# A change to a kernel

A Trainium2 kernel in raw Bass. Each change is traced through the code before it is run; then its result is given, and at the end why.

## The inputs

From the reference program:

~~~python
kernel_name = 'mk_conv_preact_d2_conv_nhwc768_r2_94e408'
~~~

The reference program's inputs, by name, type and shape:

~~~text
x: float32 [4, 32, 32, 384]
L0_conv_in_proj_w: float32 [384, 384]
L0_conv_conv_w: float32 [192, 1, 3, 3]
L0_conv_conv_b: float32 [192]
L0_conv_x_proj_w: float32 [4, 56, 192]
L0_conv_dt_projs_w: float32 [4, 192, 24]
L0_conv_dt_projs_b: float32 [4, 192]
L0_conv_A_logs: float32 [768, 16]
L0_conv_Ds: float32 [768]
L0_conv_out_norm_g: float32 [192]
L0_conv_out_norm_b: float32 [192]
L0_conv_out_proj_w: float32 [384, 192]
L1_conv_w_qkv: float32 [384, 1152]
L1_conv_b_qkv: float32 [1152]
L1_conv_w_proj: float32 [384, 384]
L1_conv_b_proj: float32 [384]
L1_conv_rel_pos_h: float32 [95, 32]
L1_conv_rel_pos_w: float32 [95, 32]
~~~

## The kernel

This version passes the check below. Parts that the changes do not touch are left out, as marked.

~~~python
from contextlib import ExitStack
import concourse.bass as bass
from concourse import mybir
P = 128
B, IMG, C = 4, 32, 384
L = IMG * IMG
CT = C // P
HALF = L // 2
DI, NST, RANK, DIRS = 192, 16, 24, 4
SEQ = DIRS * DI // P
XT = 64
ITEMS = SEQ * NST
NH, HD = 12, 32
HG = P // HD
GROUPS = NH // HG
QB = L // P
STEPS = QB * HG
REL = 2 * IMG - 1
ATT_SCALE = float(HD) ** -0.5
GN_EPS = 1e-5
LN_EPS = 1e-5
SMALL = 2.0 ** -7
DT_AT, EXP_AT, LN_AT, SERIES_AT, SERIES_END_AT, THIRD_AT, PICK_AT, DELTA_AT, DU_AT = 6, 7, 9, 7, 8, 11, 9, 11, 13
C_LAG, ACC_LAG = 3, 5
A_LOG_MAX = 80.0
TILE_ORDER = [0, 3, 1, 4, 2, 5]
F32 = mybir.dt.float32
BF16 = mybir.dt.bfloat16
U8 = mybir.dt.uint8
ALU = mybir.AluOpType
ACT = mybir.ActivationFunctionType
AX_X = mybir.AxisListType.X
KEPT = {
    "group_mean": (3 * P, C), "ident": (P, P), "to_low": (P, P), "to_high": (P, P), "turn": (P, P),
    "chan_mean": (P, P), "head_rows": (NH, C), "rel_h": (P, REL * HG), "rel_w": (P, REL * HG),
}
SCAN_MATS = {"w_in": (3 * P, C), "w_xdbl": (3 * P, 2 * P), "w_dt": (P, SEQ * P)}
ATT_MATS = {"w_qkv": (3 * P, 3 * C), "cos": (P, L), "sin": (P, L)}
TAIL_MATS = {"w_out": (2 * P, C), "w_proj": (3 * P, C)}
COLS = {
    "conv_w": 2 * 9, "conv_b": 2, "dt_b": SEQ, "a_log": SEQ * NST, "skip": 2 * DIRS,
    "norm_g": 2, "norm_b": 2, "b_qkv": 9, "b_proj": 3,
}
class Signal:
    def __init__(self, sem, per_image, unit=1):
        self.sem, self.per_image, self.unit = sem, per_image, unit
    def after(self, b, n):
        return n * self.unit
def build(nc, x, mats, cols, sel_in, onehot, out):
    ctx = ExitStack()
    with ctx:
        def sb(name, shape, dt=F32):
            return ctx.enter_context(nc.sbuf_tensor(name, shape, dt))
        def signal(name, per_image, unit=1):
            return Signal(ctx.enter_context(nc.semaphore(name)), per_image, unit)
        X = sb("residual", [P, CT, L])
        XN = sb("normed", [P, CT, L])
        W = {}
        for name, (rows, width) in (KEPT | TAIL_MATS).items():
            W[name] = sb(name, [min(rows, P), max(rows // P, 1), width])
        COL = {name: sb(name, [P, width]) for name, width in COLS.items()}
        one = sb("one", [P, 1])
        eps = sb("eps", [P, 1])
        a_neg = sb("a_neg", [P, SEQ * NST])
        a_low = sb("a_low", [P, SEQ * NST])
        a_inf = sb("a_inf", [P, SEQ * NST])
        skip_sum = sb("skip_sum", [P, 2])
        bk_scaled = sb("bk_scaled", [P, GROUPS])
        bn = sb("bn", [P, CT, 2, 6])
        mv = sb("mv", [P, CT, 2])
        gs = sb("gs", [P, CT, 2])
        g_tmp = sb("g_tmp", [P, CT])
        g_rstd = sb("g_rstd", [P, CT])
        neg_max = sb("neg_max", [P, 4])
        row_sum = sb("row_sum", [P, QB, NH])
        M0 = -(-max(sum(max(rows // P, 1) * width for rows, width in ATT_MATS.values()),
                    sum(max(rows // P, 1) * width for rows, width in SCAN_MATS.values()) + 3 * NST * P // 2) // HALF)
        arena = sb("arena", [P, M0 * HALF + 34 * L])
        PS = ctx.enter_context(nc.psum_tensor("PS", [P, 8 * HALF], F32))
        def banks(k, n=2):
            return PS[:, k * HALF:(k + n) * HALF]
        PADDED = PS[:, 2 * HALF:2 * HALF + (IMG // 2 + 2) * IMG]
        def place_mats(which, at):
            for name, (rows, width) in which.items():
                k = max(rows // P, 1)
                W[name] = arena[:, at:at + k * width].rearrange("p (k c) -> p k c", k=k)
                at += k * width
            return at
        at = place_mats(SCAN_MATS, 0)
        SEL = arena[0:3 * 2 * NST, at:at + 3 * NST * P // 2].bitcast(BF16).rearrange("p (s c) -> p s c", c=P)
        place_mats(ATT_MATS, 0)
        def from_mats(k, n=1):
            o = M0 * HALF + k * L
            return arena[:, o:o + n * L].rearrange("p (n l) -> p n l", n=n)
        U, YSB, ZS, DTS = from_mats(0, 3), from_mats(3, 3), from_mats(6, 2), from_mats(8)[:, 0, :]
        BCS = from_mats(9, 2).rearrange("p n l -> p (n l)").bitcast(BF16).rearrange("p (g l) -> p g l", g=4)
        DELTA, DU = from_mats(11, 2), from_mats(13, 2)
        SE, SQ3, SR = [from_mats(15 + k)[:, 0, :] for k in range(3)]
        MASK = from_mats(18)[:, 0, 0:L // 4].bitcast(U8)
        R3, R_HC = 3, 4
        HS, DA, BSB, DBU, HC = (from_mats(19, 2), from_mats(21, 3), from_mats(24, R3), from_mats(27, R3),
                                from_mats(30, R_HC))
        CONV = from_mats(19, 2)
        BCP = from_mats(21, 2).rearrange("p n l -> p (n l)").bitcast(BF16)[:, 0:3 * L].rearrange(
            "p (a l) -> p a l", a=3)
        REST = from_mats(23, 2)
        YF, SQ, RSTD = from_mats(11, 2), from_mats(13, 2), from_mats(15)[:, 0, :]
        QX, KX = from_mats(19, HG), from_mats(23, HG)
        V = from_mats(0, 3).rearrange("p n l -> p (n l)").rearrange("p (t c) -> p t c", t=QB)
        OT = from_mats(3, 3)
        PR = from_mats(6, 2)
        QKC = from_mats(8, 3)
        RELC = from_mats(30, 4).rearrange("p (g a) l -> p g a l", g=2)
        PT = from_mats(11, 8).rearrange("p n l -> p (n l)").rearrange("p (s j t q) -> p s j t q", s=2, j=HG, t=QB)
        RAW = [from_mats(k)[:, 0, h * HALF:(h + 1) * HALF] for k in (27, 17) for h in range(2)]
        RT1, RT2 = [from_mats(28 + k)[:, 0, :].rearrange("p (s l) -> p s l", s=2) for k in range(2)]
        OUT = from_mats(27, 3)
        RT = from_mats(10)[:, 0, :]
        columns = signal("columns_loaded", 0, 16)
        consts = signal("consts_loaded", 0, 16)
        prep = signal("consts_prepared", 0)
        a_exp = ctx.enter_context(nc.semaphore("a_exp"))
        image_done = ctx.enter_context(nc.semaphore("image_done"))
        clearing = ctx.enter_context(nc.semaphore("clearing"))
        image_open = ctx.enter_context(nc.semaphore("image_open"))
# ... lines 126 to 130 left out
        out_stored = ctx.enter_context(nc.semaphore("out_stored"))
        conv_input_done = ctx.enter_context(nc.semaphore("conv_input_done"))
# ... lines 133 to 152 left out
        bcs_loaded = signal("bcs_loaded", 12, 16)
        bslot_full = signal("bslot_full", ITEMS + SEQ)
        bslot_free = signal("bslot_free", ITEMS + SEQ)
        cslot_full = signal("cslot_full", ITEMS)
        soft_e = signal("soft_e", SEQ)
# ... lines 158 to 166 left out
        scan_done = signal("scan_done", ITEMS)
        hc_ready = signal("hc_ready", ITEMS)
        acc_done = signal("acc_done", ITEMS)
        y_saved = signal("y_saved", 3)
# ... lines 171 to 208 left out
        def steps(eng, sig, b):
            count = [0]
            def link(ins):
                count[0] += 1
                ins.then_inc(sig.sem, 1)
                eng.wait_ge(sig.sem, sig.after(b, count[0]))
            return link
        per_image = range(x_loaded.sem.num, act_step.sem.num + 1)
        def leave_image(eng, b):
            eng.sem_inc(image_done, 1)
            eng.wait_ge(image_open, b + 1)
        PREPARED = [(0, "q"), (0, "k"), (1, "q"), (2, "q"), (1, "k"), (2, "k")]
        PLACE = {(0, "q"): 0, (0, "k"): 1, (1, "q"): 0, (2, "q"): 2, (1, "k"): 1, (2, "k"): 1}
        JOBS = [[(kind, n) for kind in ("proj", "turn", "rel") for n in range(4)],
# ... lines 223 to 226 left out
        START = [(m, ()) for m in range(5)] + [(5, (0,)), (6, ()), (7, (1,)), (8, (2,)), (9, (3,)), (10, (4,)),
                                               (11, (5,)), (None, (6, 7))]
        JOB_AT = [{2 + m * 7 // 5: m for m in range(len(JOBS[1]))}, {6 + 4 * m: m for m in range(len(JOBS[2]))}, {}]
        ROPE_FOR, REL_FOR = [4, 10, 12], [4, 12, 12]
        def job_bank(phase, m):
            return 7 if phase else 4 + m % 4
        def last_use(n):
            return n - 4 if n < 6 else n - 2
        LATE = [("sums", 0), ("norm", 0, 0), ("norm", 1, 0), ("sums", 1), ("norm", 0, 1), ("norm", 1, 1),
                ("next",), None, None, ("sums", 2), ("norm", 2, 0), ("proj", 0, 0), ("proj", 1, 0), ("proj", 2, 0)]
        LATE_AT = {2 * m + 2: job for m, job in enumerate(LATE) if job}
        def norm_count(g, h):
            return 2 * h + g + 1 if g < 2 else 5 + h
        N_COLUMNS = len(COLS) + 1
        LATER = [name for name in KEPT if name != "group_mean"]
        N_CONST = len(LATER) + len(TAIL_MATS)
        block = ctx.enter_context(nc.Block())
        @block.sync
        def _(sp):
            def load_mats(which, sig):
                for name in which:
                    rows = which[name][0]
                    at = W[name][:, :, :] if name in KEPT or name in TAIL_MATS else W[name]
                    sp.dma_start(at, mats[name].rearrange("(k p) c -> p k c", k=max(rows // P, 1))
                                 ).then_inc(sig.sem, 16)
            def load_scan(i, sig):
                sp.dma_start(XN[:, :, :], x[bass.ds(i, 1), :, :].rearrange("o (k p) l -> p (o k) l", p=P)
                             ).then_inc(sig.sem, 16)
                load_mats(SCAN_MATS, sig)
                sp.dma_start(SEL, sel_in).then_inc(sig.sem, 16)
# ... lines 257 to 265 left out
            with sp.Fori(0, B) as b:
# ... lines 267 to 269 left out
                for part, ready in enumerate((bc_hi, bc_mid, bc_split)):
                    sp.wait_ge(ready.sem, ready.after(b, 1))
                    for g in range(4):
                        sp.dma_start(BCS[32 * part:32 * part + 32, g, :], BCP[32 * g:32 * g + 32, part, :]
                                     ).then_inc(bcs_loaded.sem, 16)
                sp.wait_ge(acc_done.sem, acc_done.after(b, ITEMS))
                load_mats(ATT_MATS, att_loaded)
                for j in range(HG):
                    sp.dma_start(KX[HD:3 * HD, j, :], onehot).then_inc(onehot_loaded.sem, 16)
                def operands(g, j):
                    rows = slice(HD * j, HD * j + HD)
                    return [(QX[0:HD, j, :], QKC[rows, PLACE[g, "q"], :]),
                            (KX[0:HD, j, :], QKC[rows, PLACE[g, "k"], :]),
                            (QX[HD:2 * HD, j, :], RELC[j::HG, g // 2, 0, :]),
                            (QX[2 * HD:3 * HD, j, :], RELC[j::HG, g // 2, 1, :])]
# ... lines 285 to 308 left out
        def _(pe):
            pe.wait_ge(columns.sem, 16 * N_COLUMNS)
            def half_product(dst, h, pairs):
                for k, (lhs, rhs) in enumerate(pairs):
                    last = pe.matmul(dst, lhs, rhs(h), start=(k == 0), stop=(k == len(pairs) - 1))
                return last
            def product(dst, pairs):
                for h in range(2):
                    for k, (lhs, rhs) in enumerate(pairs):
                        last = pe.matmul(dst[:, h * HALF:(h + 1) * HALF], lhs, rhs(h),
                                         start=(k == 0), stop=(k == len(pairs) - 1))
                return last
            def flat(ap):
                return lambda h: ap[:, h * HALF:(h + 1) * HALF]
            def turned(ap):
                return lambda h: ap.rearrange("p (w h) -> p h w", h=IMG)[:, h * (IMG // 2):(h + 1) * (IMG // 2), :]
            def group_stats(ready, done, n, bank):
                pe.wait_ge(ready.sem, n)
                for m in range(CT):
                    near = [k for k in range(CT) if abs(k - m) <= 1]
                    for k in near:
                        last = pe.matmul(PS[:, bank * HALF + 2 * m:bank * HALF + 2 * m + 2],
                                         W["group_mean"][:, k, m * P:(m + 1) * P], mv[:, k, :],
                                         start=(k == near[0]), stop=(k == near[-1]), skip_group_check=True)
                last.then_inc(done.sem, 1)
            group_stats(first_gn[0], first_gn[1], 1, 7)
            pe.wait_ge(xn_first.sem, 1)
            pe.wait_ge(first_mats.sem, first_mats.after(0, len(SCAN_MATS) + 1))
            xn = [flat(XN[:, k, :]) for k in range(CT)]
            def conv_input():
                product(banks(4), [(W["w_in"][:, k, 0:P], xn[k]) for k in range(CT)]).then_inc(conv_input_done, 1)
            conv_input()
            with pe.Fori(0, B) as b:
                pe.wait_ge(pads_zero.sem, pads_zero.after(b, 1))
                for part, row, first_row, n_rows in ((0, 1, 0, 15), (0, 16, 15, 2), (1, 0, 15, 16), (1, 16, 31, 1)):
                    for k in range(CT):
                        last = pe.matmul(PADDED[XT * part:XT * part + XT, row * IMG:(row + n_rows) * IMG],
                                         W["w_in"][:, k, P:DI], XN[:, k, first_row * IMG:(first_row + n_rows) * IMG],
                                         start=(k == 0), stop=(k == CT - 1), skip_group_check=True)
                last.then_inc(xh_psum.sem, 1)
                for c0, rows, bank in ((DI, P, 0), (DI + P, XT, 6)):
                    last = product(banks(bank)[0:rows, :],
                                   [(W["w_in"][:, k, c0:c0 + rows], xn[k]) for k in range(CT)])
                last.then_inc(z_psum.sem, 1)
                def x_proj(which, k):
                    for h in range(2):
                        last = pe.matmul(banks(4 + 2 * which + h, 1), W["w_xdbl"][:, k, which * P:(which + 1) * P],
                                         U[:, k, h * HALF:(h + 1) * HALF], start=(k == 0), stop=(k == 2),
                                         skip_group_check=True)
                    return last
                slot = [0]
                def b_slot():
                    if slot[0]:
                        pe.wait_ge(bslot_free.sem, bslot_free.after(b, slot[0]))
                    slot[0] += 1
                def dt_product(s):
                    b_slot()
                    t = TILE_ORDER[s]
                    product(banks(0), [(W["w_dt"][:, 0, t * P:(t + 1) * P], flat(DTS))]
                            ).then_inc(bslot_full.sem, 1)
                def broadcast(dst, i, c):
                    s, n = divmod(i, NST)
                    t = TILE_ORDER[s]
                    return product(dst, [(SEL[:, (t % 3) * NST + n, :], flat(BCS[0:96, 2 * (t // 3) + c, :]))])
                def c_product(i):
                    if i >= 2:
                        pe.wait_ge(hc_ready.sem, hc_ready.after(b, i - 1))
                    broadcast(banks(2 + 2 * (i % 2)), i, 1).then_inc(cslot_full.sem, 1)
                def accumulate(i):
                    pe.wait_ge(hc_ready.sem, hc_ready.after(b, i + 1))
                    pair, k = divmod(i, 2 * NST)
                    if k == 0 and pair:
                        pe.wait_ge(y_saved.sem, y_saved.after(b, pair))
                    for h in range(2):
                        last = pe.matmul(banks(6)[:, h * HALF:(h + 1) * HALF], W["ident"][:, 0, :],
                                         HC[:, i % R_HC, h * HALF:(h + 1) * HALF],
                                         start=(k == 0), stop=(k == 2 * NST - 1), skip_group_check=True)
                    last.then_inc(acc_done.sem, 1)
                pe.wait_ge(z_read.sem, z_read.after(b, 1))
                pe.wait_ge(u_ready.sem, u_ready.after(b, 1))
                x_proj(0, 0)
                x_proj(1, 0)
                pe.wait_ge(u_ready.sem, u_ready.after(b, 2))
                x_proj(0, 1)
                x_proj(0, 2).then_inc(xdbl_psum.sem, 1)
                x_proj(1, 1)
# ... lines 395 to 398 left out
                pe.wait_ge(bcs_loaded.sem, bcs_loaded.after(b, 12))
                for i in range(ITEMS):
                    s, n = divmod(i, NST)
                    b_slot()
                    broadcast(banks(0), i, 0).then_inc(bslot_full.sem, 1)
                    if n == DT_AT and s < SEQ - 1:
                        dt_product(s + 1)
                    if i >= C_LAG:
                        c_product(i - C_LAG)
                    if i >= ACC_LAG:
                        accumulate(i - ACC_LAG)
                def bank(k, h):
                    return banks(2 * k + h, 1)
                low, high, idn = W["to_low"][:, 0, :], W["to_high"][:, 0, :], W["ident"][:, 0, :]
                def add_sums(dst, h, lhs, rhs, start=False, stop=False):
                    return pe.matmul(dst, lhs, rhs(h), start=start, stop=stop, skip_group_check=True)
                for i in range(ITEMS, ITEMS + ACC_LAG):
                    if i - C_LAG < ITEMS:
                        c_product(i - C_LAG)
                    accumulate(i - ACC_LAG)
                    if i == ITEMS:
                        pe.wait_ge(bslot_free.sem, bslot_free.after(b, ITEMS + SEQ))
                        for h in range(2):
                            add_sums(bank(0, h), h, idn, flat(YSB[:, 0, :]), start=True)
                    elif i == ITEMS + 1:
                        for h in range(2):
                            add_sums(bank(0, h), h, low, turned(YSB[:, 1, :]))
                    elif i == ITEMS + 2:
                        pe.wait_ge(hc_ready.sem, hc_ready.after(b, ITEMS - 1))
                        for h in range(2):
                            add_sums(bank(1, h)[0:XT, :], h, idn[:, 0:XT], flat(YSB[:, 1, :]), start=True)
                pe.wait_ge(y_saved.sem, y_saved.after(b, 3))
                for h in range(2):
                    add_sums(bank(0, h), h, high, turned(YSB[:, 2, :]), stop=True)
                    add_sums(bank(1, h)[0:XT, :], h, low[:, 0:XT], turned(YSB[:, 2, :]), stop=True
                             ).then_inc(y_psum.sem, 1)
                cm = W["chan_mean"][:, 0, :]
                for h in range(2):
                    pe.wait_ge(yf_ready.sem, yf_ready.after(b, h + 1))
                    half_product(bank(2, h), h, [(cm, flat(YF[:, 0, :])), (cm[0:XT, :], flat(YF[0:XT, 1, :]))]
                                 ).then_inc(mean_psum.sem, 1)
                for h in range(2):
                    pe.wait_ge(sq_ready.sem, sq_ready.after(b, h + 1))
                    half_product(bank(3, h), h, [(cm, flat(SQ[:, 0, :])), (cm[0:XT, :], flat(SQ[0:XT, 1, :]))]
                                 ).then_inc(var_psum.sem, 1)
                for h in range(2):
                    pe.wait_ge(yg_ready.sem, yg_ready.after(b, h + 1))
                    for m in range(CT):
                        last = half_product(bank(m, h), h, [
                            (W["w_out"][:, 0, m * P:(m + 1) * P], flat(YF[:, 0, :])),
                            (W["w_out"][0:XT, 1, m * P:(m + 1) * P], flat(YF[0:XT, 1, :]))])
                        last.then_inc(op_psum.sem, 1)
                group_stats(gn_stats, gn_psum, 1, 6)
                pe.wait_ge(xn_ready.sem, xn_ready.after(b, 1))
                pe.wait_ge(att_loaded.sem, att_loaded.after(b, len(ATT_MATS)))
                def value_product(t, k):
                    if t >= 4 and k == 0:
                        pe.wait_ge(v_saved.sem, v_saved.after(b, t - 3))
                    last = pe.matmul(banks(t % 4, 1)[:, 0:C], XN[:, k, t * P:(t + 1) * P],
                                     W["w_qkv"][:, k, 2 * C:3 * C], start=(k == 0), stop=(k == CT - 1))
                    if k == CT - 1:
                        last.then_inc(v_psum.sem, 1)
                job_saved = {"proj": raw_saved, "turn": sin_done, "rel": rel_saved}
                def job(phase, m, blocks=()):
                    kind, n = JOBS[phase][m]
                    between = [(t, k) for t in blocks for k in range(CT)]
                    if phase or m >= 4:
                        before, k = JOBS[0][m - 4] if phase == 0 else \
                            JOBS[phase][m - 1] if m else JOBS[phase - 1][-1]
                        pe.wait_ge(job_saved[before].sem, job_saved[before].after(b, k + 1))
                    dst = banks(job_bank(phase, m), 1)
                    if kind == "proj":
                        tensor, h = divmod(n, 2)
                        g, side = PREPARED[tensor]
                        c0 = "qk".index(side) * C + g * P
                        if n == 1:
                            pe.wait_ge(xn_ready.sem, xn_ready.after(b, 2))
                        half_product(dst, h, [(W["w_qkv"][:, k, c0:c0 + P], xn[k]) for k in range(CT)]
                                     ).then_inc(proj_psum.sem, 1)
                    elif kind == "turn":
                        pe.wait_ge(raw_saved.sem, raw_saved.after(b, n + 1))
                        pe.matmul(dst, W["turn"][:, 0, :], RAW[n if n < 4 else n % 2], start=True, stop=True
                                  ).then_inc(turn_psum.sem, 1)
                    else:
# ... lines 483 to 498 left out
                def scores(s):
                    g, k = divmod(s, STEPS)
                    qb, j = divmod(k, HG)
                    if qb == 0:
                        pe.wait_ge(head_loaded[j].sem, head_loaded[j].after(b, 4 * (g + 1)))
                    if s >= 2:
                        pe.wait_ge(exp_done.sem, exp_done.after(b, s - 1))
                    product(banks(2 * (s % 2)), [(QX[0:3 * HD, j, qb * P:(qb + 1) * P], flat(KX[0:3 * HD, j, :]))]
                            ).then_inc(s_psum.sem, 1)
                def turn_probs(s):
                    pe.wait_ge(exp_done.sem, exp_done.after(b, s + 1))
                    if s:
                        pe.wait_ge(pt_saved.sem, pt_saved.after(b, s))
                    for t in range(QB):
                        last = pe.transpose(banks(4)[:, t * P:(t + 1) * P], PR[:, s % 2, t * P:(t + 1) * P], idn)
                    last.then_inc(pt_psum.sem, 1)
                def weigh(n):
                    g = n // QB
                    pe.wait_ge(pt_saved.sem, pt_saved.after(b, HG * (n + 1)))
                    if n:
                        pe.wait_ge(o_saved.sem, o_saved.after(b, n))
                    for t in range(QB):
                        for j in range(HG):
                            head = HG * g + j
                            last = pe.matmul(banks(6, 1)[HD * j:HD * j + HD, (n % 2) * P:(n % 2 + 1) * P],
                                             V[:, t, head * HD:(head + 1) * HD], PT[:, n % 2, j, t, :],
                                             start=(t == 0), stop=(t == QB - 1), skip_group_check=True)
                    last.then_inc(o_psum.sem, 1)
                def late(job):
# ... lines 528 to 543 left out
                    elif job[0] == "norm":
# ... lines 545 to 549 left out
                        pe.matmul(banks(7, 1), W["head_rows"][0:rows, 0, at:at + P],
                                  RT[0:rows, h * HALF:(h + 1) * HALF],
                                  start=True, stop=True).then_inc(rb_psum.sem, 1)
                    elif job[0] == "next":
                        pe.wait_ge(on_ready.sem, on_ready.after(b, 4))
# ... lines 555 to 562 left out
                def project(m, ks):
                    for k in ks:
                        last = pe.matmul(banks(m, 1), W["w_proj"][:, k, m * P:(m + 1) * P], OT[:, k, HALF:L],
                                         start=(k == 0), stop=(k == CT - 1), skip_group_check=True)
                    return last
# ... lines 568 to 602 left out
        def _(dve):
# ... lines 604 to 609 left out
            dve.tensor_reduce(skip_sum[:, :], sk, AX_X, ALU.add).then_inc(prep.sem, 1)
            dve.tensor_scalar(bk_scaled[:, :], COL["b_qkv"][:, 3:6], ATT_SCALE, None, ALU.mult).then_inc(prep.sem, 1)
            dve.wait_ge(prep.sem, 4)
            dve.wait_ge(first_x.sem, first_x.after(0, 1))
            def half_stats(src, h):
                for k in range(CT):
                    last = dve.bn_stats(bn[:, k, h, :], src[:, k, h * HALF:(h + 1) * HALF])
                return last
            def group_moments(link, stats):
                for k in range(CT):
                    last = dve.bn_aggr(mv[:, k, :], bn[:, k, :, :])
                link(last)
                link(dve.tensor_tensor(g_tmp[:, :], mv[:, :, 0], mv[:, :, 0], ALU.mult))
                dve.tensor_tensor(mv[:, :, 1], mv[:, :, 1], g_tmp[:, :], ALU.add).then_inc(stats.sem, 1)
            def group_variance(link, psum, var, n, bank):
                dve.wait_ge(psum.sem, n)
                link(dve.tensor_copy(gs[:, :, :], PS[:, bank * HALF:bank * HALF + 2 * CT].rearrange(
                    "p (m t) -> p m t", t=2)))
                link(dve.tensor_tensor(g_tmp[:, :], gs[:, :, 0], gs[:, :, 0], ALU.mult))
                link(dve.tensor_tensor(g_tmp[:, :], gs[:, :, 1], g_tmp[:, :], ALU.subtract))
                dve.tensor_scalar(g_tmp[:, :], g_tmp[:, :], GN_EPS, None, ALU.add).then_inc(var.sem, 1)
            def normalise(rstd, n, src, at=slice(0, L)):
                dve.wait_ge(rstd.sem, n)
                for k in range(CT):
                    last = dve.tensor_scalar(XN[:, k, at], src[:, k, at], gs[:, k, 0:1], g_rstd[:, k:k + 1],
                                             ALU.subtract, ALU.mult)
                return last
# ... lines 637 to 642 left out
            with dve.Fori(0, B) as b:
                link = steps(dve, dve_step, b)
                dve.memset(PADDED[0:XT, 0:IMG], 0.0)
                dve.memset(PADDED[XT:P, (IMG // 2 + 1) * IMG:(IMG // 2 + 2) * IMG], 0.0).then_inc(pads_zero.sem, 1)
                grid = banks(4).rearrange("p (h w) -> p h w", h=IMG)
                padded = PADDED.rearrange("p (h w) -> p h w", w=IMG)
                wc = COL["conv_w"]
                for m, src, rows in ((0, grid, IMG), (1, padded, IMG // 2)):
# ... lines 651 to 655 left out
                    for tap in [0, 1, 2, 3, 5, 6, 7, 8]:
# ... lines 657 to 662 left out
                        last = dve.scalar_tensor_tensor(
                            out=dst, in0=src[:, y0 + dy + m:y1 + dy + m, x0 + dx:x1 + dx],
                            scalar=wc[:, 9 * m + tap:9 * m + tap + 1], in1=dst, op0=ALU.mult, op1=ALU.add)
                    last.then_inc(conv_done.sem, 1)
                dve.wait_ge(bc_hi.sem, bc_hi.after(b, 1))
# ... lines 668 to 672 left out
                def soft_series(s):
                    dve.wait_ge(soft_e.sem, soft_e.after(b, s + 1))
                    dve.tensor_scalar(MASK, SE, SMALL, None, ALU.is_lt)
                    dve.scalar_tensor_tensor(out=SQ3, in0=SE, scalar=-1.5, in1=SE, op0=ALU.add,
                                             op1=ALU.mult).then_inc(soft_q2.sem, 1)
                def soft_series_end(s):
                    dve.wait_ge(soft_q2.sem, soft_q2.after(b, s + 1))
                    dve.scalar_tensor_tensor(out=SQ3, in0=SQ3, scalar=3.0, in1=SE, op0=ALU.add,
                                             op1=ALU.mult).then_inc(soft_q.sem, 1)
                def soft_pick(s):
                    dve.wait_ge(soft_ln.sem, soft_ln.after(b, s + 1))
                    dve.wait_ge(soft_q3.sem, soft_q3.after(b, s + 1))
                    dve.copy_predicated(DELTA[:, s % 2, :], MASK, SQ3).then_inc(soft_log.sem, 1)
                def scan(i):
                    s = i // NST
                    dve.wait_ge(da_ready.sem, da_ready.after(b, i + 1))
                    dve.wait_ge(dbu_ready.sem, dbu_ready.after(b, i + 1))
                    if i >= 2:
                        dve.wait_ge(hc_ready.sem, hc_ready.after(b, i - 1))
                    step = 1 if TILE_ORDER[s] < 3 else -1
                    dve.tensor_tensor_scan(HS[:, i % 2, ::step], DA[:, i % 3, ::step], DBU[:, i % R3, ::step],
                                           0.0, ALU.mult, ALU.add).then_inc(scan_done.sem, 1)
                def times_c(i):
                    dve.wait_ge(scan_done.sem, scan_done.after(b, i + 1))
                    dve.wait_ge(cslot_full.sem, cslot_full.after(b, i + 1))
                    if i >= R_HC:
                        dve.wait_ge(acc_done.sem, acc_done.after(b, i - R_HC + 1))
                    dve.tensor_tensor(HC[:, i % R_HC, :], HS[:, i % 2, :], banks(2 + 2 * (i % 2)), ALU.mult
                                      ).then_inc(hc_ready.sem, 1)
                soft_series(0)
                soft_series_end(0)
                dve.wait_ge(soft_q.sem, soft_q.after(b, 1))
                dve.tensor_scalar(SQ3, SQ3, 1.0 / 3.0, None, ALU.mult).then_inc(soft_q3.sem, 1)
                soft_pick(0)
                dve.wait_ge(soft_log.sem, soft_log.after(b, 1))
                dve.tensor_tensor(DELTA[:, 0, :], DELTA[:, 0, :], SR, ALU.add).then_inc(delta_ready.sem, 1)
                dve.wait_ge(delta_ready.sem, delta_ready.after(b, 1))
                dve.tensor_tensor(DU[:, 0, :], DELTA[:, 0, :], U[:, TILE_ORDER[0] % 3, :], ALU.mult
                                  ).then_inc(du_ready.sem, 1)
                dve.wait_ge(du_ready.sem, du_ready.after(b, 1))
                dve.wait_ge(bslot_free.sem, bslot_free.after(b, 1 + dt_before(0)))
                dve.tensor_tensor(DBU[:, 0, :], DU[:, 0, :], BSB[:, 0, :], ALU.mult).then_inc(dbu_ready.sem, 1)
                for i in range(ITEMS):
                    s, n = divmod(i, NST)
                    scan(i)
                    if i:
                        times_c(i - 1)
                    if s < SEQ - 1 and n == SERIES_AT:
                        soft_series(s + 1)
                    if s < SEQ - 1 and n == SERIES_END_AT:
                        soft_series_end(s + 1)
                    if s < SEQ - 1 and n == PICK_AT:
                        soft_pick(s + 1)
                times_c(ITEMS - 1)
                def half(h):
                    return slice(h * HALF, (h + 1) * HALF)
                def bank(k, h):
                    return banks(2 * k + h, 1)
                for h in range(2):
                    dve.wait_ge(y_psum.sem, y_psum.after(b, h + 1))
                    for m, rows in ((0, P), (1, XT)):
                        last = dve.scalar_tensor_tensor(out=YF[0:rows, m, half(h)], in0=U[0:rows, m, half(h)],
                                                        scalar=skip_sum[0:rows, m:m + 1], in1=bank(m, h)[0:rows, :],
                                                        op0=ALU.mult, op1=ALU.add)
                    last.then_inc(yf_ready.sem, 1)
                for h in range(2):
                    dve.wait_ge(yf_ready.sem, yf_ready.after(b, h + 1))
                    dve.wait_ge(mean_psum.sem, mean_psum.after(b, h + 1))
                    for m, rows in ((0, P), (1, XT)):
                        last = dve.tensor_tensor(YF[0:rows, m, half(h)], YF[0:rows, m, half(h)], bank(2, h)[0:rows, :],
                                                 ALU.subtract)
                    last.then_inc(yc_ready.sem, 1)
                for h in range(2):
                    dve.wait_ge(rstd_ready.sem, rstd_ready.after(b, h + 1))
                    for m, rows in ((0, P), (1, XT)):
                        last = dve.scalar_tensor_tensor(
                            out=YF[0:rows, m, half(h)], in0=YF[0:rows, m, half(h)],
                            scalar=COL["norm_g"][0:rows, m:m + 1],
                            in1=RSTD[0:rows, half(h)], op0=ALU.mult, op1=ALU.mult)
                    link(last)
                    for m, rows in ((0, P), (1, XT)):
                        last = dve.scalar_tensor_tensor(
                            out=YF[0:rows, m, half(h)], in0=YF[0:rows, m, half(h)],
# ... lines 756 to 803 left out
                def save_turned(s):
                    n = s // HG
                    dve.wait_ge(pt_psum.sem, pt_psum.after(b, s + 1))
                    if n >= 2:
                        dve.wait_ge(o_psum.sem, o_psum.after(b, n - 1))
                    dve.tensor_copy(PT[:, n % 2, s % HG, :, :], banks(4).rearrange("p (t q) -> p t q", t=QB)
                                    ).then_inc(pt_saved.sem, 1)
# ... lines 811 to 834 left out
                def invert_sums(which):
                    last_step = (2 * STEPS, 2 * STEPS + STEPS // 2, 3 * STEPS)[which]
                    rows = row_sum[:, :, 0:2 * HG] if which == 0 else \
                        row_sum[:, (which - 1) * QB // 2:which * QB // 2, 2 * HG:3 * HG]
                    dve.wait_ge(exp_done.sem, exp_done.after(b, last_step))
                    dve.reciprocal(rows, rows).then_inc(rs_ready.sem, 1)
                for m in range(len(JOBS[0])):
                    job(0, m)
                for s in range(STEPS * GROUPS):
# ... lines 844 to 847 left out
                    dve.tensor_reduce(neg_max[:, s % 4:s % 4 + 1], banks(2 * (s % 2)), AX_X, ALU.max,
                                      negate=True).then_inc(max_done.sem, 1)
                    if k - 1 in JOB_AT[g]:
                        job(g + 1, JOB_AT[g][k - 1])
# ... lines 852 to 873 left out
        def _(act):
            act.wait_ge(columns.sem, 16 * N_COLUMNS)
            act.wait_ge(prep.sem, 1)
            act.activation(a_neg[:, :], a_low[:, :], ACT.Exp).then_inc(a_exp, 1)
            act.wait_ge(a_exp, 1)
            act.mul(a_neg[:, :], a_neg[:, :], -1.0).then_inc(prep.sem, 1)
# ... lines 880 to 883 left out
            act.wait_ge(a_exp, 2)
            act.activation(g_rstd[:, :], g_rstd[:, :], ACT.Exp, scale=-0.5).then_inc(first_gn[3].sem, 1)
            with act.Fori(0, B) as b:
                link = steps(act, act_step, b)
                def by_column(ap):
                    return ap.rearrange("p (h w) -> p w h", h=IMG)
                def grid(ap):
                    return ap.rearrange("p (w h) -> p w h", h=IMG)
                for m, src in ((0, banks(4)), (1, PADDED[:, IMG:(IMG // 2 + 1) * IMG])):
                    if m == 0:
                        act.wait_ge(conv_input_done, b + 1)
                    else:
                        act.wait_ge(xh_psum.sem, xh_psum.after(b, 1))
                    act.activation(CONV[:, m, 0:src.shape[1]], src, ACT.Identity, bias=COL["conv_b"][:, m:m + 1],
                                   scale=COL["conv_w"][:, 9 * m + 4:9 * m + 5]).then_inc(centre_done.sem, 1)
                act.wait_ge(conv_done.sem, conv_done.after(b, 1))
                act.activation(U[:, 0, :], CONV[:, 0, :], ACT.Silu).then_inc(u_ready.sem, 1)
                act.wait_ge(z_psum.sem, z_psum.after(b, 1))
                act.activation(ZS[:, 0, :], banks(0), ACT.Silu)
                act.activation(ZS[0:XT, 1, :], banks(6)[0:XT, :], ACT.Silu).then_inc(z_read.sem, 1)
                act.activation(grid(U[XT:P, 1, :]), by_column(CONV[0:XT, 0, :]), ACT.Silu)
                act.activation(grid(U[0:XT, 2, :]), by_column(CONV[XT:P, 0, :]), ACT.Silu)
                act.wait_ge(conv_done.sem, conv_done.after(b, 2))
                for h in range(2):
                    src = CONV[XT * h:XT * h + XT, 1, 0:HALF]
                    act.activation(U[0:XT, 1, h * HALF:(h + 1) * HALF], src, ACT.Silu)
                    last = act.activation(grid(U[XT:P, 2, :])[:, :, h * (IMG // 2):(h + 1) * (IMG // 2)],
                                          src.rearrange("p (h w) -> p w h", w=IMG), ACT.Silu)
                last.then_inc(u_ready.sem, 1)
                act.preload_act_table_set("natural_log_exp_and_others")
                act.wait_ge(xdbl_psum.sem, xdbl_psum.after(b, 1))
                act.activation(DTS, banks(4), ACT.Copy).then_inc(dts_saved.sem, 1)
                slot = [0]
                def soft(s):
                    t = TILE_ORDER[s]
                    slot[0] += 1
                    act.wait_ge(bslot_full.sem, bslot_full.after(b, slot[0]))
                    bias = COL["dt_b"][:, t:t + 1]
                    if s:
                        act.wait_ge(delta_ready.sem, delta_ready.after(b, s))
                    link(act.activation(SE, banks(0), ACT.Abs, bias=bias))
                    act.activation(SR, banks(0), ACT.Relu, bias=bias).then_inc(bslot_free.sem, 1)
                def soft_exp(s):
                    act.activation(SE, SE, ACT.Exp, scale=-1.0).then_inc(soft_e.sem, 1)
                def soft_log1p(s):
                    act.wait_ge(soft_e.sem, soft_e.after(b, s + 1))
                    act.activation(DELTA[:, s % 2, :], SE, ACT.Ln, bias=one[:, 0:1]).then_inc(soft_ln.sem, 1)
                def soft_third(s):
                    act.wait_ge(soft_q.sem, soft_q.after(b, s + 1))
                    act.activation(SQ3, SQ3, ACT.Copy, scale=1.0 / 3.0).then_inc(soft_q3.sem, 1)
                def decay(i):
                    s, n = divmod(i, NST)
                    if n == 0:
                        act.wait_ge(delta_ready.sem, delta_ready.after(b, s + 1))
                    if i >= 3:
                        act.wait_ge(scan_done.sem, scan_done.after(b, i - 2))
                    at = TILE_ORDER[s] * NST + n
                    act.activation(DA[:, i % 3, :], DELTA[:, s % 2, :], ACT.Exp, bias=a_inf[:, at:at + 1],
                                   scale=a_neg[:, at:at + 1]).then_inc(da_ready.sem, 1)
                act.wait_ge(xdbl_psum.sem, xdbl_psum.after(b, 2))
                act.activation(BCP[:, 0, :], banks(6), ACT.Copy).then_inc(bc_hi.sem, 1)
                soft(0)
                soft_exp(0)
                soft_log1p(0)
                for i in range(ITEMS):
                    s, n = divmod(i, NST)
                    slot[0] += 1
                    act.wait_ge(bslot_full.sem, bslot_full.after(b, slot[0]))
                    if i >= R3:
                        act.wait_ge(dbu_ready.sem, dbu_ready.after(b, i - R3 + 1))
                    act.activation(BSB[:, i % R3, :], banks(0), ACT.Copy).then_inc(bslot_free.sem, 1)
                    decay(i)
                    if n == DT_AT and s < SEQ - 1:
                        soft(s + 1)
                    if n == EXP_AT and s < SEQ - 1:
                        soft_exp(s + 1)
                    if n == LN_AT and s < SEQ - 1:
                        soft_log1p(s + 1)
                    if n == THIRD_AT and s < SEQ - 1:
                        soft_third(s + 1)
                    pair, k = divmod(i, 2 * NST)
                    if (k == ACC_LAG - 1 and pair) or i == ITEMS - 1:
                        done = pair if i != ITEMS - 1 else pair + 1
                        act.wait_ge(acc_done.sem, acc_done.after(b, 2 * NST * done))
                        act.activation(YSB[:, done - 1, :], banks(6), ACT.Copy).then_inc(y_saved.sem, 1)
                def half(h):
                    return slice(h * HALF, (h + 1) * HALF)
                for h in range(2):
                    act.wait_ge(yc_ready.sem, yc_ready.after(b, h + 1))
                    act.activation(SQ[:, 0, half(h)], YF[:, 0, half(h)], ACT.Square)
                    act.activation(SQ[0:XT, 1, half(h)], YF[0:XT, 1, half(h)], ACT.Square).then_inc(sq_ready.sem, 1)
                for h in range(2):
                    act.wait_ge(var_psum.sem, var_psum.after(b, h + 1))
                    link(act.activation(RSTD[:, half(h)], banks(6 + h, 1), ACT.Ln, bias=eps[:, 0:1]))
                    act.activation(RSTD[:, half(h)], RSTD[:, half(h)], ACT.Exp, scale=-0.5).then_inc(rstd_ready.sem, 1)
                def group_rstd(n):
                    act.wait_ge(gn_var.sem, gn_var.after(b, n))
                    link(act.activation(g_rstd[:, :], g_tmp[:, :], ACT.Ln))
                    act.activation(g_rstd[:, :], g_rstd[:, :], ACT.Exp, scale=-0.5).then_inc(gn_rstd.sem, 1)
                group_rstd(1)
                def save_v(t):
                    act.wait_ge(v_psum.sem, v_psum.after(b, t + 1))
                    act.activation(V[:, t, :], banks(t % 4, 1)[:, 0:C], ACT.Copy).then_inc(v_saved.sem, 1)
                def job(phase, m):
                    kind, n = JOBS[phase][m]
                    if kind != "proj":
                        return
                    act.wait_ge(proj_psum.sem, proj_psum.after(b, n + 1))
                    if n >= 4:
                        act.wait_ge(turn_psum.sem, turn_psum.after(b, last_use(n) + 1))
                        act.wait_ge(cos_done.sem, cos_done.after(b, last_use(n) + 1))
                    g, side = PREPARED[n // 2]
                    bias = COL["b_qkv"][:, g:g + 1] if side == "q" else bk_scaled[:, g:g + 1]
                    act.activation(RAW[n if n < 4 else n % 2], banks(job_bank(phase, m), 1), ACT.Identity, bias=bias,
                                   scale=1.0 if side == "q" else ATT_SCALE).then_inc(raw_saved.sem, 1)
                def save_turned(s):
                    n = s // HG
                    act.wait_ge(pt_psum.sem, pt_psum.after(b, s + 1))
                    if n >= 2:
                        act.wait_ge(o_psum.sem, o_psum.after(b, n - 1))
                    act.activation(PT[:, n % 2, s % HG, :, :], banks(4).rearrange("p (t q) -> p t q", t=QB),
                                   ACT.Copy).then_inc(pt_saved.sem, 1)
                def save_sums(n):
                    g, qb = divmod(n, QB)
                    act.wait_ge(o_psum.sem, o_psum.after(b, n + 1))
                    act.activation(OT[:, g, qb * P:(qb + 1) * P], banks(6, 1)[:, (n % 2) * P:(n % 2 + 1) * P],
                                   ACT.Copy).then_inc(o_saved.sem, 1)
                for m, blocks in START:
                    if m is not None:
# ... lines 1013 to 1015 left out
                for s in range(STEPS * GROUPS):
                    g, k = divmod(s, STEPS)
                    qb, j = divmod(k, HG)
                    act.wait_ge(max_done.sem, max_done.after(b, s + 1))
                    if s >= 2:
                        act.wait_ge(pt_psum.sem, pt_psum.after(b, s - 1))
                    at = HG * g + j
                    act.activation(PR[:, s % 2, :], banks(2 * (s % 2)), ACT.Exp, bias=neg_max[:, s % 4:s % 4 + 1],
                                   accum_out=row_sum[:, qb, at:at + 1]).then_inc(exp_done.sem, 1)
                    if k - 1 in JOB_AT[g]:
                        job(g + 1, JOB_AT[g][k - 1])
# ... lines 1027 to 1036 left out
        def _(pool):
            with pool.Fori(0, B) as b:
                def delta(s):
                    pool.wait_ge(soft_log.sem, soft_log.after(b, s + 1))
                    pool.tensor_tensor(DELTA[:, s % 2, :], DELTA[:, s % 2, :], SR, ALU.add
                                       ).then_inc(delta_ready.sem, 1)
                def times_u(s):
                    pool.wait_ge(delta_ready.sem, delta_ready.after(b, s + 1))
                    pool.tensor_tensor(DU[:, s % 2, :], DELTA[:, s % 2, :], U[:, TILE_ORDER[s] % 3, :], ALU.mult
                                       ).then_inc(du_ready.sem, 1)
                pool.wait_ge(dbu_ready.sem, dbu_ready.after(b, 1))
                for i in range(1, ITEMS):
# ... lines 1049 to 1052 left out
                    if i >= R3:
                        pool.wait_ge(scan_done.sem, scan_done.after(b, i - R3 + 1))
                    pool.tensor_tensor(DBU[:, i % R3, :], DU[:, s % 2, :], BSB[:, i % R3, :], ALU.mult
                                       ).then_inc(dbu_ready.sem, 1)
# ... lines 1057 to 1075 left out
def dt_before(i):
    s, n = divmod(i, NST)
    return 1 + s + (1 if n > DT_AT and s < SEQ - 1 else 0)
def kernel(x, L0_conv_in_proj_w, L0_conv_conv_w, L0_conv_conv_b, L0_conv_x_proj_w, L0_conv_dt_projs_w,
# ... lines 1080 to 1087 left out
    def halves(v, twice=False):
        v = np.asarray(v)
        o = np.zeros((P, 2) + v.shape[1:], f)
        o[:, 0] = v[:P]
        o[:XT, 1] = v[P:]
        if twice:
            o[XT:, 1] = v[P:]
        return o
    def tiles(v):
        return np.ascontiguousarray(np.asarray(v).reshape(-1, P).T)
# ... lines 1098 to 1164 left out
    def given(name, a, dtype=f):
        a = np.ascontiguousarray(a, dtype)
        arrays[name] = a
        return nc.dram_tensor(name, a.shape, mybir.dt.from_np(a.dtype), kind="ExternalInput").ap()
# ... lines 1169 to 1173 left out
    out_ap = nc.dram_tensor("out_t", (B, C, L), F32, kind="ExternalOutput").ap()
# ... lines 1175 to 1179 left out
~~~

## The check

Each version is built for the chip and then run in the instruction-level simulator with its race detector on. The run must end, and the outputs must be finite and agree with the reference within bounds. A version can fail by a data race, a semaphore race, a deadlock, NaN or inf, wrong values, a read of memory that it has not written, or a refusal by the build. The simulator fills memory that was never written with NaN and refuses most reads of bytes that still belong to an earlier tile.

## Change 1, to the kernel above

~~~diff
--- before.py
+++ after.py
@@ -20,7 +20,8 @@
 GN_EPS = 1e-5
 LN_EPS = 1e-5
 SMALL = 2.0 ** -7
-DT_AT, EXP_AT, LN_AT, SERIES_AT, SERIES_END_AT, THIRD_AT, PICK_AT, DELTA_AT, DU_AT = 6, 7, 9, 7, 8, 11, 9, 11, 13
+DT_AT, EXP_AT, LN_AT, SERIES_AT, SERIES_END_AT, THIRD_AT, PICK_AT, DELTA_AT, DU_AT = 6, 5, 7, 6, 7, 9, 10, 12, 14
+B_AHEAD = 2
 C_LAG, ACC_LAG = 3, 5
 A_LOG_MAX = 80.0
 TILE_ORDER = [0, 3, 1, 4, 2, 5]
@@ -79,6 +80,7 @@
         PS = ctx.enter_context(nc.psum_tensor("PS", [P, 8 * HALF], F32))
         def banks(k, n=2):
             return PS[:, k * HALF:(k + n) * HALF]
+        C_PSUM, DA = banks(2), banks(4)
         PADDED = PS[:, 2 * HALF:2 * HALF + (IMG // 2 + 2) * IMG]
         def place_mats(which, at):
             for name, (rows, width) in which.items():
@@ -98,8 +100,7 @@
         SE, SQ3, SR = [from_mats(15 + k)[:, 0, :] for k in range(3)]
         MASK = from_mats(18)[:, 0, 0:L // 4].bitcast(U8)
         R3, R_HC = 3, 4
-        HS, DA, BSB, DBU, HC = (from_mats(19, 2), from_mats(21, 3), from_mats(24, R3), from_mats(27, R3),
-                                from_mats(30, R_HC))
+        HS, BSB, DBU, HC = from_mats(19, 2), from_mats(24, R3), from_mats(27, R3), from_mats(30, R_HC)
         CONV = from_mats(19, 2)
         BCP = from_mats(21, 2).rearrange("p n l -> p (n l)").bitcast(BF16)[:, 0:3 * L].rearrange(
             "p (a l) -> p a l", a=3)
@@ -371,9 +372,9 @@
                     t = TILE_ORDER[s]
                     return product(dst, [(SEL[:, (t % 3) * NST + n, :], flat(BCS[0:96, 2 * (t // 3) + c, :]))])
                 def c_product(i):
-                    if i >= 2:
-                        pe.wait_ge(hc_ready.sem, hc_ready.after(b, i - 1))
-                    broadcast(banks(2 + 2 * (i % 2)), i, 1).then_inc(cslot_full.sem, 1)
+                    if i >= 1:
+                        pe.wait_ge(hc_ready.sem, hc_ready.after(b, i))
+                    broadcast(C_PSUM, i, 1).then_inc(cslot_full.sem, 1)
                 def accumulate(i):
                     pe.wait_ge(hc_ready.sem, hc_ready.after(b, i + 1))
                     pair, k = divmod(i, 2 * NST)
@@ -423,10 +424,9 @@
                     elif i == ITEMS + 1:
                         for h in range(2):
                             add_sums(bank(0, h), h, low, turned(YSB[:, 1, :]))
-                    elif i == ITEMS + 2:
-                        pe.wait_ge(hc_ready.sem, hc_ready.after(b, ITEMS - 1))
-                        for h in range(2):
-                            add_sums(bank(1, h)[0:XT, :], h, idn[:, 0:XT], flat(YSB[:, 1, :]), start=True)
+                pe.wait_ge(hc_ready.sem, hc_ready.after(b, ITEMS))
+                for h in range(2):
+                    add_sums(bank(1, h)[0:XT, :], h, idn[:, 0:XT], flat(YSB[:, 1, :]), start=True)
                 pe.wait_ge(y_saved.sem, y_saved.after(b, 3))
                 for h in range(2):
                     add_sums(bank(0, h), h, high, turned(YSB[:, 2, :]), stop=True)
@@ -690,14 +690,14 @@
                     if i >= 2:
                         dve.wait_ge(hc_ready.sem, hc_ready.after(b, i - 1))
                     step = 1 if TILE_ORDER[s] < 3 else -1
-                    dve.tensor_tensor_scan(HS[:, i % 2, ::step], DA[:, i % 3, ::step], DBU[:, i % R3, ::step],
+                    dve.tensor_tensor_scan(HS[:, i % 2, ::step], DA[:, ::step], DBU[:, i % R3, ::step],
                                            0.0, ALU.mult, ALU.add).then_inc(scan_done.sem, 1)
                 def times_c(i):
                     dve.wait_ge(scan_done.sem, scan_done.after(b, i + 1))
                     dve.wait_ge(cslot_full.sem, cslot_full.after(b, i + 1))
                     if i >= R_HC:
                         dve.wait_ge(acc_done.sem, acc_done.after(b, i - R_HC + 1))
-                    dve.tensor_tensor(HC[:, i % R_HC, :], HS[:, i % 2, :], banks(2 + 2 * (i % 2)), ALU.mult
+                    dve.tensor_tensor(HC[:, i % R_HC, :], HS[:, i % 2, :], C_PSUM, ALU.mult
                                       ).then_inc(hc_ready.sem, 1)
                 soft_series(0)
                 soft_series_end(0)
@@ -935,26 +935,32 @@
                     s, n = divmod(i, NST)
                     if n == 0:
                         act.wait_ge(delta_ready.sem, delta_ready.after(b, s + 1))
-                    if i >= 3:
-                        act.wait_ge(scan_done.sem, scan_done.after(b, i - 2))
+                    if i >= 1:
+                        act.wait_ge(scan_done.sem, scan_done.after(b, i))
                     at = TILE_ORDER[s] * NST + n
-                    act.activation(DA[:, i % 3, :], DELTA[:, s % 2, :], ACT.Exp, bias=a_inf[:, at:at + 1],
+                    act.activation(DA, DELTA[:, s % 2, :], ACT.Exp, bias=a_inf[:, at:at + 1],
                                    scale=a_neg[:, at:at + 1]).then_inc(da_ready.sem, 1)
                 act.wait_ge(xdbl_psum.sem, xdbl_psum.after(b, 2))
                 act.activation(BCP[:, 0, :], banks(6), ACT.Copy).then_inc(bc_hi.sem, 1)
-                soft(0)
-                soft_exp(0)
-                soft_log1p(0)
-                for i in range(ITEMS):
+                def take_b(i):
                     s, n = divmod(i, NST)
                     slot[0] += 1
                     act.wait_ge(bslot_full.sem, bslot_full.after(b, slot[0]))
                     if i >= R3:
                         act.wait_ge(dbu_ready.sem, dbu_ready.after(b, i - R3 + 1))
                     act.activation(BSB[:, i % R3, :], banks(0), ACT.Copy).then_inc(bslot_free.sem, 1)
-                    decay(i)
                     if n == DT_AT and s < SEQ - 1:
                         soft(s + 1)
+                soft(0)
+                soft_exp(0)
+                soft_log1p(0)
+                for i in range(B_AHEAD):
+                    take_b(i)
+                for i in range(ITEMS):
+                    s, n = divmod(i, NST)
+                    decay(i)
+                    if i + B_AHEAD < ITEMS:
+                        take_b(i + B_AHEAD)
                     if n == EXP_AT and s < SEQ - 1:
                         soft_exp(s + 1)
                     if n == LN_AT and s < SEQ - 1:
~~~

### Trace

1. Hunks in order.
 - Constants: EXP/LN/SERIES/SERIES_END/THIRD/PICK/DELTA/DU become 5/7/6/7/9/10/12/14, DT_AT stays 6, and `B_AHEAD = 2` is new.
 - `C_PSUM, DA = banks(2), banks(4)`: C gets PSUM banks 2-3 only, and the decay tile gets banks 4-5 as a single slot.
 - Arena: DA leaves from_mats(21,3). HS, BSB, DBU and HC keep their places.
 - `c_product`: one C slot, with the wait now hc_ready >= i.
 - PE epilogue: the `ITEMS + 2` branch moves behind the loop with hc_ready >= ITEMS.
 - DVE: `scan` reads `DA[:, ::step]`, and `times_c` reads C_PSUM.
 - ACT: `decay` waits scan_done >= i. `take_b` holds the B copy and `soft`. Two copies run before the loop, and copy i+2 runs in iteration i.

2. Operand legality of DA in PSUM. ACT writes fp32 there, a 4-byte dtype. The scan takes DA from PSUM and DBU from SBUF. The Trainium skill's PSUM page allows VectorE one tensor input from PSUM, so this is within the rule. `times_c` likewise has HS in SBUF and C in PSUM. Each 1024-wide operand spans two banks, as the old C operands did. Legal.

3. Who else holds banks 4-5 when `decay(0)` writes? `x_proj(0, ·)` wrote them. ACT waits xdbl_psum >= 1 and copies `DTS` from banks(4) on its own queue before decay(0). That DTS copy's completion also feeds dt_product(0), whose result ACT awaits as slot 1 in soft(0). The DVE convolution reading `grid` finished before conv_done, which ACT awaited. At the other end, bank(2,h) is written for the mean after yf_ready, which DVE issues after all scans. No overlap.

4. DA handshake. i=0: no wait, write, da_ready=1; scan(0) waits da_ready >= 1. i=1: scan_done >= 1, so scan(0) has read. i=95: scan_done >= 95. Each write follows the completed read, and each read follows da_ready. The single slot is ordered, bank collision included.

5. C handshake. c_product(1) waits hc_ready >= 1, which is times_c(0) complete. times_c(1) waits cslot_full >= 2. c_product(95) waits hc_ready >= 95. PE never writes banks 2-3 beside the DVE read. The moved add_sums on bank(1,h) waits hc_ready >= 96, after times_c(95) has read C_PSUM. The removed branch carried only its hc_ready >= 95 wait, which 96 covers. Closed.

6. B slots, early trips. PE order is dt(0), B0..B6, dt(1), B7 and so on. ACT order is soft(0), take_b(0), take_b(1), decay(0), take_b(2)... and take_b(6) calls soft(1) straight after copying B6. The orders agree: slot 1 is dt(0), slots 2..8 are B0..B6, slot 9 is dt(1). BSB: take_b(3) runs at ACT iteration 1 and waits dbu_ready >= 1, which is DVE's first DBU, itself waiting on bslot_free >= 2, already met. In general take_b(i+2) waits dbu_ready >= i, so DBU(i-1) has read its slot. BSB slot 0 overlaps REST in from_mats(24), but B0 exists only after bcs_loaded >= 12, which follows bc_split.

7. Softplus timing. take_b(6) with soft(1) runs in ACT iteration 4. soft_exp(1) is in iteration 5, and DVE's soft_series(1) at n=6 waits for soft_e >= 2. soft_log1p follows at ACT 7, series_end at DVE 7, soft_third at ACT 9 and soft_pick at DVE 10. When DVE stands at n=6, ACT needs only to finish decay(5) and take_b(7). B7 needs dt(1) freed, which soft(1) did. PE iteration 6 needs hc_ready >= 3, given by DVE iteration 3. No cycle here. The Pool's calls at DELTA_AT and DU_AT are left out, so their exact place is not judged.

8. Does the lookahead meet the points where ACT owes PE something? ACT's unchanged tail of the loop is `if (k == ACC_LAG - 1 and pair)` then `act.wait_ge(acc_done.sem, acc_done.after(b, 2 * NST * done))`, a copy of banks(6), and y_saved. With ACC_LAG 5 and 2*NST = 32, the first such trip is i=36 (pair 1, k 4), and it waits acc_done >= 32. It comes after `take_b(i + B_AHEAD)` in the same iteration, which is take_b(38).

9. PE side. accumulate(31) is issued in PE iteration 36, giving acc_done 32. PE iteration 37 issues B37, then c_product(34), then accumulate(32): pair 1, k 0, so `pe.wait_ge(y_saved.sem, y_saved.after(b, pair))` wants y_saved >= 1. PE stops there, with B38 belonging to iteration 38.

10. Counting bslot_full at that stop. B0..B37 are 38 increments. dt products so far are dt(0), dt(1) after B6 and dt(2) after B22, which is 3. Total 41. ACT's take_b(38) increments its `slot` to 39 + 3 = 42 and waits bslot_full >= 42. The value can reach only 41, because the 42nd increment comes from `broadcast(banks(0), i, 0)` at i=38, behind PE's y_saved wait.

11. Could y_saved arrive another way? Its only printed increment is ACT's `act.activation(YSB[:, done - 1, :], banks(6), ACT.Copy)`, behind take_b(38) on the same ACT program. Could PE run past its wait? PE is one instruction program, and both the broadcast and its increment come after `accumulate` of the previous iteration. So PE waits for ACT's copy, and ACT waits for PE's B38. The cycle is closed.

12. Did the old code avoid this? In it ACT iteration 36 took B36, issued in PE iteration 36 before accumulate(31). Then the YSB copy ran and released iteration 37. One step of lookahead would need B37, which PE issues before accumulate(32). Two steps need B38, one trip too far. With B_AHEAD 2 and the save left at k=4, the cycle is independent of timing.

13. Does anything stop earlier? Trips 0 to 35 close by steps 4 to 7. decay(32) needs delta_ready >= 3, with its inputs from the second tile's pick at DVE trip 26. c_product(34) in PE 37 needs hc_ready >= 34, or times_c(33), in DVE trip 34, which needs da(34) and dbu(34). ACT has passed both, having finished trip 35.

14. Weighing. The PSUM moves are ordered and legal, and no earlier data race appeared. The mutual wait at ACT trip 36 / PE trip 37 occurs in the first image on every schedule: ACT at bslot_full 42 with 41 posted, PE at y_saved 1 with 0 posted. DVE and Pool drain and stop behind them. The forecast is that the run never ends.

Verdict before the run: it deadlocks (chance of passing: 3 in 100).

### Result

The version deadlocked.

~~~text
DeadlockException: Deadlock detected!
simulate(): machine quiescent with 40 timeline(s) still parked — deadlock:
  core 0 I-109: parked on SemWait { wait: SyncWait { sync_type: semaphore, id: 153, ant_name: Some("acc_done"), wait_mode: sem_ge_imm, wait_value: Some(96), wait_reg: None }, receive_overhead_ns: 0 }
  core 0 I-4030: parked on SemWait { wait: SyncWait { sync_type: semaphore, id: 140, ant_name: Some("cslot_full"), wait_mode: sem_ge_imm, wait_value: Some(36), wait_reg: None }, receive_overhead_ns: 11 }
  core 0 I-5451: parked on SemWait { wait: SyncWait { sync_type: semaphore, id: 138, ant_name: Some("bslot_full"), wait_mode: sem_ge_imm, wait_value: Some(42), wait_reg: None }, receive_overhead_ns: 4 }
  core 0 I-601: parked on SemWait { wait: SyncWait { sync_type: semaphore, id: 154, ant_name: Some("y_saved"), wait_mode: sem_ge_imm, wait_value: Some(1), wait_reg: None }, receive_overhead_ns: 29 }
[cut]
~~~

## Trying a fix

Steps 8 to 12 found this: `bslot_full` 42 is ACT at `take_b(38)`, `y_saved` 1 is PE before `accumulate(32)`. The save must follow `take_b(37)` but precede `take_b(38)`, hence k = `ACC_LAG - B_AHEAD`; the next pair gets the same cure. The message is cut.

~~~diff
--- before.py
+++ after.py
@@ -969,5 +969,5 @@
                         soft_third(s + 1)
                     pair, k = divmod(i, 2 * NST)
-                    if (k == ACC_LAG - 1 and pair) or i == ITEMS - 1:
+                    if (k == ACC_LAG - B_AHEAD and pair) or i == ITEMS - 1:
                         done = pair if i != ITEMS - 1 else pair + 1
                         act.wait_ge(acc_done.sem, acc_done.after(b, 2 * NST * done))
~~~

ACT now saves at trips 35 and 67, after B37 and B69. PE has issued `accumulate(31)` or `accumulate(63)` by then, so `acc_done` reaches 32 or 64 without another ACT step, and `y_saved` releases PE. The final save still waits for 96, with every B copied. The remaining risk is a second fault beyond item 35, or in Pool's left-out calls; the printed handshakes close, so passing is likely. Chance of passing: 90 in 100.

The patched version passed the check.

The run confirms that this one-line move cures the cycle and that no second fault stops the simulated run; the patched version was not run on a chip. `B_AHEAD` and both PSUM moves stay. It gives up `decay(36)` and `decay(68)` ahead of their saves. "must follow `take_b(37)`" is false: `accumulate(31)` precedes B37 in PE order, so a save right after `take_b(36)` would also do.

## Why change 1 failed

The rule comes from the code: each engine runs its program in order, so a wait cannot be met by an increment that stands behind another wait needing this engine's own later step. The Trainium skill's page on debugging hangs names unsatisfiable semaphore waits as a cause, so a chip would hang too (not run). Before the change, ACT's copy in the saving trip was one that PE posts before it needs the save.

The trace in hindsight. Steps 8 to 11 decided it and hold. Step 13 has a slip that changes nothing: trip 26 lies in the second tile, but `soft_pick(s + 1)` there is the third tile's pick, which `decay(32)` needs. Step 7 left the Pool's calls at `DELTA_AT` and `DU_AT` unjudged because their lines are left out; the passing run of the patched version shows that they close in the simulator. The ordering of the new PSUM slots in steps 4 and 5 is carried over unchanged by the patched version, which supports them there.

To carry over. When a consumer's copies are moved ahead by some items in an in-order engine program, check each release that now stands behind an early copy, in the same trip or a later one: count whether the producer must already have passed a wait on that release to issue the item now fetched early.
